# Adaptive-LayerNorm transformer block with gated cumulative token mixing and SwiGLU layers

A Trainium2 kernel in raw Bass, and a series of changes to it. Each change is traced through the code, then its result is given.

The kernel runs one block over 2048 tokens in four chunks of 512. Each chunk passes through a modulated LayerNorm, q/k/v projections, a running weighted average, a mixing SwiGLU layer and a feed-forward SwiGLU layer. The main loop walks eight blocks of eight hidden tiles, and the normalisation, projection and scan of later chunks are woven between those tiles at fixed tile numbers. The projections, the sums of squares and the SwiGLU layers multiply float32r high and low parts, and every hand-over of PSUM banks `tr_ps` follows the list `TRANSIT`: for the entry at index `n`, TensorE awaits `tr_free` at `n` before it writes and the reader awaits `tr_full` at `n + 1`. The five engine programs are written by hand and are ordered only by semaphores; several buffers share bytes, such as `sq_k` with `h_tok` and each `_raw` tensor with its `_lo` tensor.

## The inputs

The reference program's inputs, by name, type and shape:

~~~text
L0_attn_x: float32 [1, 2048, 256]
L0_attn_w_qkv: float32 [768, 256]
L0_attn_w_swiglu: float32 [2048, 256]
L0_attn_w_out: float32 [256, 1024]
L0_ffn_w_gate: float32 [1024, 256]
L0_ffn_w_up: float32 [1024, 256]
L0_ffn_w_down: float32 [256, 1024]
L0_c: float32 [1, 256]
L0_wmod: float32 [256, 1536]
~~~

## The kernel

This version passes the check below.

~~~python
import concourse.bass as bass
from concourse import mybir
from contextlib import ExitStack
P = 128
S, D, F = 2048, 256, 1024
CH = 512
NC = S // CH
TT = CH // P
KD = D // P
J = F // P
LN_EPS = 1e-05
RMS_EPS = 1.1920929e-07
CUM_EPS = 1e-06
GATE_MIN = 0.25
MIX, FFN = 0, 1
BLOCKS = [(MIX, 0)]
for _c in range(NC - 1):
    BLOCKS += [(MIX, _c + 1), (FFN, _c)]
BLOCKS.append((FFN, NC - 1))
NB = len(BLOCKS)
LN_EXP, SILU = "natural_log_exp_and_others", "silu_and_others"
LAG = 2
HS_SLOTS = LAG + 1
PROJECT_IN = {1: 2, 3: 3}
SCAN_IN = {0: 1, 2: 2, 4: 3}
SCAN_AT = {0: 3, 2: 1, 4: 1}
TRANSIT = [(w, 0) for w in "hkqvs"] + [(w, 1) for w in "hkqvs"]
for _b in range(1, NB + 1):
    _mix = BLOCKS[_b - 1][0] == MIX
    if _b in PROJECT_IN:
        TRANSIT += [("back", _b - 1)] + [(w, PROJECT_IN[_b]) for w in "hkq"]
        TRANSIT += [("x", BLOCKS[_b - 1][1])] * _mix + [("v", PROJECT_IN[_b])]
    else:
        TRANSIT += [("s", SCAN_IN.get(_b))] * (_b in SCAN_IN) + [("back", _b - 1)]
        TRANSIT += [("x", BLOCKS[_b - 1][1])] * _mix
PARTS = "kqv"
def turn(what, which):
    return TRANSIT.index((what, which))
def adaln_kernel(nc, x_d, c_d, wmod_d, wqkv_d, wmix_up_d, wmix_out_d, wffn_up_d, wffn_down_d, out_d):
    f32, f32r = mybir.dt.float32, mybir.dt.float32r
    ACT, ALU = mybir.ActivationFunctionType, mybir.AluOpType
    ctx = ExitStack()
    with ctx:
        at = [(nc.sbuf_base + 63) // 64 * 64]
        names = {}
        def place(name, shape, dt, offset=None):
            size = 4
            for n in shape[1:]:
                size *= n
            if offset is None:
                offset = at[0]
                at[0] += (size + 31) // 32 * 32
                assert at[0] <= nc.sbuf_usable_end, (name, at[0])
            names[name] = offset
            return nc.alloc_sbuf_tensor_at(name, shape, dt, offset=offset)
        def split_pair(name, shape):
            hi = place(name + "_hi", shape, f32r)
            lo = place(name + "_lo", shape, f32r)
            return hi, lo, place(name + "_raw", shape, f32, offset=names[name + "_lo"])
        wqkv_hi, wqkv_lo, wqkv_raw = split_pair("wqkv", [P, 3, KD, D])
        up_hi, up_lo, up_raw, down_hi, down_lo, down_raw = ([None, None] for _ in range(6))
        for layer, name in ((MIX, "mix"), (FFN, "ffn")):
            up_hi[layer], up_lo[layer], up_raw[layer] = split_pair(name + "_up", [P, J, KD, 2, P])
            down_hi[layer], down_lo[layer], down_raw[layer] = split_pair(name + "_down", [P, J, D])
        tok = place("tok", [P, NC, TT, D], f32)
        h_tok = place("h_tok", [P, TT, D], f32)
        hs_tok = place("hs_tok", [P, TT, D], f32)
        x2_tok = place("x2_tok", [P, TT, D], f32)
        out_fm = place("out_fm", [P, KD, CH], f32)
        x2_fm = place("x2_fm", [P, KD, CH], f32, offset=names["out_fm"])
        h_hi, h_lo = (place(n, [P, KD, CH], f32r) for n in ("h_hi", "h_lo"))
        y_hi, y_lo = (place(n, [P, KD, CH], f32r) for n in ("y_hi", "y_lo"))
        x2_hi, x2_lo = (place(n, [P, KD, CH], f32r) for n in ("x2_hi", "x2_lo"))
        q_fm, k_fm, v_fm = (place(n, [P, KD, CH], f32) for n in ("q_fm", "k_fm", "v_fm"))
        sq_q = place("sq_q", [P, KD, CH], f32, offset=names["hs_tok"])
        sq_k = place("sq_k", [P, KD, CH], f32, offset=names["h_tok"])
        sq_k0 = place("sq_k0", [P, KD, CH], f32, offset=names["x2_tok"])
        ss_hi, ss_lo = (place(n, [P, 2, CH], f32r) for n in ("ss_hi", "ss_lo"))
        hid = place("hid", [P, 2, CH], f32)
        hid_hi = place("hid_hi", [P, HS_SLOTS, CH], f32r)
        hid_lo = place("hid_lo", [P, HS_SLOTS, CH], f32r)
        wmod = place("wmod", [P, KD, 6 * D], f32, offset=names["hid_hi"])
        assert names["hid_lo"] == names["hid_hi"] + HS_SLOTS * CH * 4 and KD * 6 * D == 2 * HS_SLOTS * CH
        mod_scale, mod_shift, gate_tok = (place(n, [P, D], f32) for n in ("mod_scale", "mod_shift", "gate_tok"))
        ident = place("ident", [P, P], f32)
        ones_r = place("ones_r", [P, P], f32r)
        ones = place("ones", [P, P], f32, offset=names["x2_hi"])
        silu_c = place("silu_c", [P, KD], f32)
        silu_c_wide = place("silu_c_wide", [P, KD, P], f32, offset=names["x2_lo"])
        c_sb = place("c_sb", [P, KD], f32)
        cols = place("cols", [P, 6, KD], f32)
        col_t = place("col_t", [P, 2, KD], f32)
        stats = place("stats", [P, TT, 6], f32)
        mean_var = place("mean_var", [P, TT, 2], f32)
        rstd = place("rstd", [P, TT], f32)
        stats2 = place("stats2", [P, TT, 6], f32)
        mean_var2 = place("mean_var2", [P, TT, 2], f32)
        rstd2 = place("rstd2", [P, TT], f32)
        h_sum = place("h_sum", [P, TT], f32)
        h_rms = place("h_rms", [P, TT], f32)
        minus_half = place("minus_half", [P, TT], f32)
        one_col = place("one_col", [P, 1], f32)
        eps_col = place("eps_col", [P, 1], f32)
        carry = place("carry", [P, 2, KD], f32)
        def pb(name):
            return ctx.enter_context(nc.psum_tensor(name, [P, CH], f32))
        gate_ps = [pb(f"gate_ps{n}") for n in range(2)]
        up_ps = [pb(f"up_ps{n}") for n in range(2)]
        out_ps = [pb(f"out_ps{n}") for n in range(KD)]
        tr_ps = [pb(f"tr_ps{n}") for n in range(2)]
        r_q = sq_q[:, 0, :]
        def k_squares(c):
            return sq_k0 if c == 0 else sq_k
        def sem(name):
            return ctx.enter_context(nc.semaphore(name))
        c_in, wqkv_in = sem("c_in"), sem("wqkv_in")
        wmod_in = [sem(f"wmod_in{n}") for n in range(2)]
        tok_in = [sem(f"tok_in{n}") for n in range(NC)]
        up_in, down_in = ([sem(f"{n}_in{layer}") for layer in (MIX, FFN)] for n in ("up", "down"))
        consts, ident_ok, ones_ok = sem("consts"), sem("ident_ok"), sem("ones_ok")
        silu_c_ok, wide_ok = sem("silu_c_ok"), sem("wide_ok")
        mod_ps_ok, mod_ok, cols_ok = sem("mod_ps_ok"), sem("mod_ok"), sem("cols_ok")
        dve_step, pool_step, act_step = sem("dve_step"), sem("pool_step"), sem("act_step")
        wqkv_hi_ok, wqkv_lo_ok = sem("wqkv_hi_ok"), sem("wqkv_lo_ok")
        w_hi_ok, w_lo_ok = ([sem(f"{n}{layer}") for layer in (MIX, FFN)] for n in ("w_hi_ok", "w_lo_ok"))
        stats_ok, rstd_ok, norm_ok = sem("stats_ok"), sem("rstd_ok"), sem("norm_ok")
        h_ok, h_sum_ok, h_rms_ok, hs_ok = sem("h_ok"), sem("h_sum_ok"), sem("h_rms_ok"), sem("hs_ok")
        resid_ok = sem("resid_ok")
        tr_full = [sem(f"tr_full{n}") for n in range(2)]
        tr_free = [sem(f"tr_free{n}") for n in range(2)]
        h_hi_ok, h_lo_ok = sem("h_hi_ok"), sem("h_lo_ok")
        sq_ok, ss_ok, qkv_ok = sem("sq_ok"), sem("ss_ok"), sem("qkv_ok")
        rk_ok, rq_ok, kn_ok, qn_ok, w_ok, e_ok = (sem(n) for n in ("rk_ok", "rq_ok", "kn_ok", "qn_ok", "w_ok", "e_ok"))
        den_ok, ln_ok, guess_ok = sem("den_ok"), sem("ln_ok"), sem("guess_ok")
        y_ok, y_hi_ok, y_lo_ok = (sem(n) for n in ("y_ok", "y_hi_ok", "y_lo_ok"))
        gate_full, up_full, silu_ok, hid_ok, hid_hi_ok, hid_lo_ok, down_done = (
            sem(n) for n in ("gate_full", "up_full", "silu_ok", "hid_ok", "hid_hi_ok", "hid_lo_ok", "down_done"))
        out_taken, x2_ok, stats2_ok, rstd2_ok = sem("out_taken"), sem("x2_ok"), sem("stats2_ok"), sem("rstd2_ok")
        x2_fm_ok, x2_hi_ok, x2_lo_ok = sem("x2_fm_ok"), sem("x2_hi_ok"), sem("x2_lo_ok")
        final_ok, stored = sem("final_ok"), sem("stored")
        def sums_of_squares(engine, wait_ge, link, c):
            for n, (what, sq) in enumerate((("k", k_squares(c)), ("q", sq_q))):
                for f in range(KD):
                    wait_ge(tr_free[f], turn(what, c) + 1)
                if c >= 1:
                    wait_ge(tr_full[n], turn("s", c - 1) + 1)
                link(engine.tensor_tensor(sq[:, 0, :], sq[:, 0, :], sq[:, 1, :], ALU.add))
                link(engine.tensor_scalar(ss_hi[:, n, :], sq[:, 0, :], 1.0, 0.0, ALU.mult, ALU.add))
                engine.tensor_tensor(ss_lo[:, n, :], sq[:, 0, :], ss_hi[:, n, :].bitcast(f32), ALU.subtract).then_inc(ss_ok, 1)
        def y_low(engine, wait_ge, c):
            if c >= 1:
                wait_ge(up_full, J * (BLOCKS.index((MIX, c - 1)) + 1))
            for f in range(KD):
                wait_ge(y_hi_ok, KD * c + f + 1)
                engine.tensor_tensor(y_lo[:, f, :], v_fm[:, f, :], y_hi[:, f, :].bitcast(f32), ALU.subtract).then_inc(y_lo_ok, 1)
        block = ctx.enter_context(nc.Block())
        @block.sync
        def _(sp):
            sp.dma_start(c_sb[:, :], c_d).then_inc(c_in, 16)
            sp.dma_start(wmod[:, :, 0:2 * D], wmod_d[:, :, 0:2 * D]).then_inc(wmod_in[0], 16)
            tok_v = x_d.rearrange("a (c t p) d -> p (a c) t d", p=P, t=TT)
            sp.dma_start(tok[:, 0], tok_v[:, 0]).then_inc(tok_in[0], 16)
            sp.dma_start(wqkv_raw[:, :, :, :], wqkv_d).then_inc(wqkv_in, 16)
            sp.dma_start(wmod[:, :, 2 * D:6 * D], wmod_d[:, :, 2 * D:6 * D]).then_inc(wmod_in[1], 16)
            sp.dma_start(tok[:, 1], tok_v[:, 1]).then_inc(tok_in[1], 16)
            half = J // 2
            for n in range(2):
                sp.dma_start(up_raw[MIX][:, n * half:(n + 1) * half], wmix_up_d[:, n * half:(n + 1) * half]).then_inc(up_in[MIX], 16)
            sp.dma_start(down_raw[MIX][:, :, :], wmix_out_d).then_inc(down_in[MIX], 16)
            for n in range(2):
                sp.dma_start(up_raw[FFN][:, n * half:(n + 1) * half], wffn_up_d[:, n * half:(n + 1) * half]).then_inc(up_in[FFN], 16)
            sp.dma_start(down_raw[FFN][:, :, :], wffn_down_d).then_inc(down_in[FFN], 16)
            for c in range(2, NC):
                sp.dma_start(tok[:, c], tok_v[:, c]).then_inc(tok_in[c], 16)
            out_v = out_d.rearrange("a (c t p) d -> p (a c) t d", p=P, t=TT)
            for c in range(NC):
                for f in range(2):
                    sp.wait_ge(tr_free[f], turn("back", BLOCKS.index((FFN, c))) + 1)
                    sp.dma_start(out_v[:, c, 2 * f:2 * f + 2], tok[:, c, 2 * f:2 * f + 2]).then_inc(stored, 16)
            sp.wait_ge(stored, 16 * 2 * NC)
        @block.tensor
        def _(pe):
            def modulation():
                pe.wait_ge(wide_ok, KD)
                pe.wait_ge(wmod_in[0], 16)
                for k in range(KD):
                    last = nc.tensor.matmul(gate_ps[0][:, :], silu_c_wide[:, k, :], wmod[:, k, 0:2 * D], start=k == 0, stop=k == KD - 1)
                last.then_inc(mod_ps_ok, 1)
            def modulation_gate():
                pe.wait_ge(wmod_in[1], 16)
                for k in range(KD):
                    last = nc.tensor.matmul(gate_ps[1][:, 0:D], silu_c_wide[:, k, :], wmod[:, k, 2 * D:3 * D], start=k == 0, stop=k == KD - 1)
                last.then_inc(mod_ps_ok, 1)
            def modulation_columns():
                for m in range(2, 6):
                    for f in range(KD):
                        for k in range(KD):
                            col = m * D + f * P
                            last = nc.tensor.matmul(up_ps[0][:, m * KD + f:m * KD + f + 1], wmod[:, k, col:col + P],
                                                    silu_c[:, k:k + 1], start=k == 0, stop=k == KD - 1)
                last.then_inc(mod_ps_ok, 1)
            def transit_transpose(what, which, src):
                n = turn(what, which)
                for f in range(KD):
                    if n >= 1:
                        pe.wait_ge(tr_free[f], n)
                    for t in range(TT):
                        last = nc.tensor.transpose(tr_ps[f][:, t * P:(t + 1) * P], src[:, t, f * P:(f + 1) * P], ident[:, :])
                    last.then_inc(tr_full[f], 1)
            def transit_h(c):
                pe.wait_ge(hs_ok, c + 1)
                transit_transpose("h", c, hs_tok)
            def transit_x(c):
                pe.wait_ge(x2_ok, c + 1)
                transit_transpose("x", c, x2_tok)
            def transit_back(b):
                n = turn("back", b)
                pe.wait_ge(out_taken, KD * (b + 1))
                for g in range(2):
                    pe.wait_ge(tr_free[g], n)
                    for u in range(2):
                        for f in range(KD):
                            col = (u * KD + f) * P
                            tt = 2 * g + u
                            last = nc.tensor.transpose(tr_ps[g][:, col:col + P], out_fm[:, f, tt * P:(tt + 1) * P], ident[:, :])
                    last.then_inc(tr_full[g], 1)
            def project(what, c):
                part = PARTS.index(what)
                n = turn(what, c)
                if what == "k":
                    for f in range(KD):
                        pe.wait_ge(tr_free[f], turn("h", c) + 1)
                if c == 0:
                    pe.wait_ge(wqkv_lo_ok, part + 1)
                for f in range(KD):
                    pe.wait_ge(tr_free[f], n)
                    cols_f = slice(f * P, (f + 1) * P)
                    for k in range(KD):
                        nc.tensor.matmul(tr_ps[f][:, :], wqkv_hi[:, part, k, cols_f], h_hi[:, k, :], start=k == 0, stop=False)
                        nc.tensor.matmul(tr_ps[f][:, :], wqkv_hi[:, part, k, cols_f], h_lo[:, k, :], start=False, stop=False)
                        last = nc.tensor.matmul(tr_ps[f][:, :], wqkv_lo[:, part, k, cols_f], h_hi[:, k, :], start=False, stop=k == KD - 1)
                    last.then_inc(tr_full[f], 1)
            def sums(c):
                n = turn("s", c)
                for f in range(2):
                    pe.wait_ge(ss_ok, 2 * c + f + 1)
                    pe.wait_ge(tr_free[f], n)
                    nc.tensor.matmul(tr_ps[f][:, :], ones_r[:, :], ss_hi[:, f, :], start=True, stop=False)
                    nc.tensor.matmul(tr_ps[f][:, :], ones_r[:, :], ss_lo[:, f, :], start=False, stop=True).then_inc(tr_full[f], 1)
            def hidden_tile(t):
                b, j = divmod(t, J)
                layer, c = BLOCKS[b]
                src_hi, src_lo = (y_hi, y_lo) if layer == MIX else (x2_hi, x2_lo)
                if j == 0:
                    pe.wait_ge(y_lo_ok if layer == MIX else x2_lo_ok, KD * (c + 1))
                if c == 0:
                    pe.wait_ge(w_lo_ok[layer], 2 * j + 1)
                hi, lo = up_hi[layer], up_lo[layer]
                for which, bank, taken, full in ((1, gate_ps[t % 2], silu_ok, gate_full), (0, up_ps[t % 2], hid_ok, up_full)):
                    if t >= 2:
                        pe.wait_ge(taken, t - 1)
                    for k in range(KD):
                        nc.tensor.matmul(bank[:, :], hi[:, j, k, which, :], src_hi[:, k, :], start=k == 0, stop=False)
                        nc.tensor.matmul(bank[:, :], hi[:, j, k, which, :], src_lo[:, k, :], start=False, stop=False)
                        last = nc.tensor.matmul(bank[:, :], lo[:, j, k, which, :], src_hi[:, k, :], start=False, stop=k == KD - 1)
                    last.then_inc(full, 1)
            def down_tile(t):
                b, j = divmod(t, J)
                layer, c = BLOCKS[b]
                pe.wait_ge(hid_lo_ok, t + 1)
                if c == 0:
                    pe.wait_ge(w_lo_ok[layer], 2 * j + 2)
                if j == 0 and b >= 1:
                    pe.wait_ge(out_taken, KD * b)
                hi, lo = down_hi[layer], down_lo[layer]
                s = t % HS_SLOTS
                for f in range(KD):
                    cols_f = slice(f * P, (f + 1) * P)
                    nc.tensor.matmul(out_ps[f][:, :], hi[:, j, cols_f], hid_hi[:, s, :], start=j == 0, stop=False)
                    nc.tensor.matmul(out_ps[f][:, :], hi[:, j, cols_f], hid_lo[:, s, :], start=False, stop=False)
                    last = nc.tensor.matmul(out_ps[f][:, :], lo[:, j, cols_f], hid_hi[:, s, :], start=False, stop=j == J - 1)
                last.then_inc(down_done, 1)
            modulation()
            pe.wait_ge(ident_ok, 1)
            transit_h(0)
            modulation_gate()
            for what in "kqv":
                project(what, 0)
            pe.wait_ge(ones_ok, 1)
            sums(0)
            modulation_columns()
            pe.wait_ge(cols_ok, 1)
            for t in range(NB * J):
                b, j = divmod(t, J)
                hidden_tile(t)
                if t >= LAG:
                    down_tile(t - LAG)
                if b == 0:
                    if j == 0:
                        transit_h(1)
                    if 1 <= j < 4:
                        project("kqv"[j - 1], 1)
                    if j == 3:
                        sums(1)
                elif b in PROJECT_IN:
                    c = PROJECT_IN[b]
                    if j == 2:
                        transit_back(b - 1)
                    if j == 3:
                        transit_h(c)
                    if j in (4, 5):
                        project("kq"[j - 4], c)
                    if j == 6 and BLOCKS[b - 1][0] == MIX:
                        transit_x(BLOCKS[b - 1][1])
                    if j == 7:
                        project("v", c)
                elif b in SCAN_IN:
                    if j == 0:
                        sums(SCAN_IN[b])
                    if j == 4:
                        transit_back(b - 1)
                    if j == 7:
                        transit_x(BLOCKS[b - 1][1])
                else:
                    if j == 2:
                        transit_back(b - 1)
                    if j == 6 and BLOCKS[b - 1][0] == MIX:
                        transit_x(BLOCKS[b - 1][1])
            for t in range(NB * J - LAG, NB * J):
                down_tile(t)
            transit_back(NB - 1)
        @block.scalar
        def _(act):
            def take_h(c):
                n = turn("h", c)
                for f in range(KD):
                    act.wait_ge(tr_full[f], n + 1)
                    nc.scalar.activation(h_hi[:, f, :], tr_ps[f][:, :], ACT.Copy).then_inc(h_hi_ok, 1)
            def take_squares(what, c):
                dst, sq = (q_fm, sq_q) if what == "q" else (k_fm, k_squares(c))
                n = turn(what, c)
                if c >= 1 and what == "q":
                    act.wait_ge(y_ok, KD * c)
                if c >= 1 and what == "k":
                    act.wait_ge(y_ok, KD * c)
                    act.wait_ge(resid_ok, c + 1)
                for f in range(KD):
                    act.wait_ge(tr_full[f], n + 1)
                    nc.scalar.activation(dst[:, f, :], tr_ps[f][:, :], ACT.Copy).then_inc(qkv_ok, 1)
                    nc.scalar.activation(sq[:, f, :], tr_ps[f][:, :], ACT.Square).then_inc(tr_free[f], 1)
            def take_v(c):
                n = turn("v", c)
                if c >= 1:
                    act.wait_ge(y_lo_ok, KD * c)
                for f in range(KD):
                    act.wait_ge(tr_full[f], n + 1)
                    nc.scalar.activation(v_fm[:, f, :], tr_ps[f][:, :], ACT.Copy).then_inc(tr_free[f], 1)
            def rms_factors(c):
                n = turn("s", c)
                r_k = k_squares(c)[:, 0, :]
                for f, r, done in ((0, r_k, rk_ok), (1, r_q, rq_ok)):
                    act.wait_ge(tr_full[f], n + 1)
                    nc.scalar.activation(r, tr_ps[f][:, :], ACT.Ln, scale=1.0 / D, bias=eps_col[:, :]).then_inc(tr_free[f], 1)
                    act.wait_ge(tr_free[f], n + 1)
                    nc.scalar.activation(r, r, ACT.Exp, scale=-0.5).then_inc(done, 1)
            def exp_k(c):
                for f in range(KD):
                    act.wait_ge(kn_ok, KD * c + f + 1)
                    nc.scalar.activation(k_fm[:, f, :], k_fm[:, f, :], ACT.Exp).then_inc(w_ok, 1)
            def exp_q(c):
                for f in range(KD):
                    act.wait_ge(qn_ok, KD * c + f + 1)
                    nc.scalar.activation(q_fm[:, f, :], q_fm[:, f, :], ACT.Exp, scale=-1.0).then_inc(e_ok, 1)
            def recip_guess(c):
                for f in range(KD):
                    act.wait_ge(den_ok, KD * c + f + 1)
                    nc.scalar.activation(k_fm[:, f, :], q_fm[:, f, :], ACT.Ln).then_inc(ln_ok, 1)
                    act.wait_ge(ln_ok, KD * c + f + 1)
                    nc.scalar.activation(k_fm[:, f, :], k_fm[:, f, :], ACT.Exp, scale=-1.0).then_inc(guess_ok, 1)
            def y_high(c):
                if c >= 1:
                    act.wait_ge(up_full, J * (BLOCKS.index((MIX, c - 1)) + 1))
                for f in range(KD):
                    act.wait_ge(y_ok, KD * c + f + 1)
                    nc.scalar.activation(y_hi[:, f, :], v_fm[:, f, :], ACT.Copy).then_inc(y_hi_ok, 1)
            def h_squares(c):
                act.wait_ge(h_ok, c + 1)
                if c >= 1:
                    act.wait_ge(qn_ok, KD * c)
                for t in range(TT):
                    last = nc.scalar.activation(hs_tok[:, t, :], h_tok[:, t, :], ACT.Square, accum_out=h_sum[:, t:t + 1])
                last.then_inc(h_sum_ok, 1)
            def take_out(b):
                layer, c = BLOCKS[b]
                if b >= 1:
                    act.wait_ge(tr_full[1], turn("back", b - 1) + 1)
                    if BLOCKS[b - 1][0] == MIX:
                        act.wait_ge(x2_lo_ok, KD * (BLOCKS[b - 1][1] + 1))
                act.wait_ge(down_done, J * (b + 1))
                gate = cols[:, 2 if layer == MIX else 5, :]
                for f in range(KD):
                    nc.scalar.activation(out_fm[:, f, :], out_ps[f][:, :], ACT.Copy, scale=gate[:, f:f + 1]).then_inc(out_taken, 1)
            def take_x(c):
                n = turn("x", c)
                for f in range(KD):
                    act.wait_ge(tr_full[f], n + 1)
                    nc.scalar.activation(x2_fm[:, f, :], tr_ps[f][:, :], ACT.Identity, scale=cols[:, 4, f:f + 1],
                                         bias=cols[:, 3, f:f + 1]).then_inc(tr_free[f], 1)
                if c >= 1:
                    act.wait_ge(up_full, J * (BLOCKS.index((FFN, c - 1)) + 1))
                for f in range(KD):
                    act.wait_ge(tr_free[f], n + 1)
                    nc.scalar.activation(x2_hi[:, f, :], x2_fm[:, f, :], ACT.Copy).then_inc(x2_hi_ok, 1)
            def split_hi(layer, j):
                nc.scalar.activation(up_hi[layer][:, j], up_raw[layer][:, j], ACT.Copy).then_inc(w_hi_ok[layer], 1)
                nc.scalar.activation(down_hi[layer][:, j], down_raw[layer][:, j], ACT.Copy).then_inc(w_hi_ok[layer], 1)
            def silu_tile(t):
                act.wait_ge(gate_full, t + 1)
                if t >= 2:
                    act.wait_ge(hid_lo_ok, t - 1)
                nc.scalar.activation(hid[:, t % 2, :], gate_ps[t % 2][:, :], ACT.Silu).then_inc(silu_ok, 1)
            def hi_tile(t):
                act.wait_ge(hid_ok, t + 1)
                if t >= HS_SLOTS:
                    act.wait_ge(down_done, t - HS_SLOTS + 1)
                nc.scalar.activation(hid_hi[:, t % HS_SLOTS, :], hid[:, t % 2, :], ACT.Copy).then_inc(hid_hi_ok, 1)
            act.wait_ge(c_in, 16)
            nc.scalar.activation(silu_c[:, :], c_sb[:, :], ACT.Silu).then_inc(silu_c_ok, 1)
            nc.scalar.preload_act_table_set(LN_EXP)
            act.wait_ge(consts, 1)
            h_squares(0)
            act.wait_ge(wqkv_in, 16)
            for part in range(3):
                nc.scalar.activation(wqkv_hi[:, part], wqkv_raw[:, part], ACT.Copy).then_inc(wqkv_hi_ok, 1)
            take_h(0)
            take_squares("k", 0)
            take_squares("q", 0)
            take_v(0)
            rms_factors(0)
            exp_k(0)
            exp_q(0)
            act.wait_ge(up_in[MIX], 32)
            act.wait_ge(down_in[MIX], 16)
            for j in range(J // 2):
                split_hi(MIX, j)
            recip_guess(0)
            nc.scalar.preload_act_table_set(SILU)
            y_high(0)
            h_squares(1)
            for j in range(J // 2, J):
                split_hi(MIX, j)
            act.wait_ge(cols_ok, 1)
            for t in range(NB * J + 1):
                b, j = divmod(t, J)
                if t < NB * J:
                    silu_tile(t)
                if t >= 1:
                    hi_tile(t - 1)
                if b == NB:
                    break
                if b == 0:
                    if j == 0:
                        take_h(1)
                    if j in (1, 2):
                        take_squares("kq"[j - 1], 1)
                    if j == 3:
                        take_v(1)
                if b in SCAN_IN:
                    if j == SCAN_AT[b]:
                        nc.scalar.preload_act_table_set(LN_EXP)
                        rms_factors(SCAN_IN[b])
                    if j == SCAN_AT[b] + 1:
                        nc.scalar.preload_act_table_set(LN_EXP)
                        exp_k(SCAN_IN[b])
                        exp_q(SCAN_IN[b])
                    if j == SCAN_AT[b] + 3:
                        nc.scalar.preload_act_table_set(LN_EXP)
                        recip_guess(SCAN_IN[b])
                    if j in (SCAN_AT[b], SCAN_AT[b] + 1, SCAN_AT[b] + 3):
                        nc.scalar.preload_act_table_set(SILU)
                    if j == (7 if b == 0 else 6):
                        y_high(SCAN_IN[b])
                if b == 0:
                    continue
                if j == 0 and b - 1 in SCAN_IN and b >= 2:
                    take_x(BLOCKS[b - 2][1])
                if j == 1:
                    take_out(b - 1)
                if b == 1:
                    if j == 0:
                        act.wait_ge(up_in[FFN], 32)
                        act.wait_ge(down_in[FFN], 16)
                    split_hi(FFN, j)
                if b in PROJECT_IN:
                    c = PROJECT_IN[b]
                    if j == 2:
                        h_squares(c)
                    if j == 3:
                        take_h(c)
                    if j in (4, 5):
                        take_squares("kq"[j - 4], c)
                    if j == 7:
                        take_v(c)
                if b not in SCAN_IN and j == 6 and BLOCKS[b - 1][0] == MIX:
                    take_x(BLOCKS[b - 1][1])
            take_out(NB - 1)
        @block.vector
        def _(dve):
            steps = [0]
            def link(ins):
                steps[0] += 1
                ins.then_inc(dve_step, 1)
                dve.wait_ge(dve_step, steps[0])
            def token_stats(src, st, mv, done):
                for t in range(TT):
                    last = nc.vector.bn_stats(st[:, t, :], src[:, t, :])
                link(last)
                for t in range(TT):
                    last = nc.vector.bn_aggr(mv[:, t, :], st[:, t, :])
                last.then_inc(done, 1)
            def normalise(dst, src, mv, rs, rs_ok, n, done):
                dve.wait_ge(rs_ok, n)
                for t in range(TT):
                    last = nc.vector.tensor_scalar(dst[:, t, :], src[:, t, :], mv[:, t, 0:1], rs[:, t:t + 1], ALU.subtract, ALU.mult)
                last.then_inc(done, 1)
            def ln1_stats(c):
                dve.wait_ge(tok_in[c], 16)
                token_stats(tok[:, c], stats, mean_var, stats_ok)
            def ln1_normalise(c):
                dve.wait_ge(resid_ok, c)
                if c >= 2:
                    dve.wait_ge(kn_ok, KD * c)
                normalise(h_tok, tok[:, c], mean_var, rstd, rstd_ok, c + 1, norm_ok)
            def take_h(c):
                for f in range(KD):
                    dve.wait_ge(h_hi_ok, KD * c + f + 1)
                    nc.vector.tensor_tensor(h_lo[:, f, :], tr_ps[f][:, :], h_hi[:, f, :].bitcast(f32), ALU.subtract).then_inc(tr_free[f], 1)
            def k_norm(c):
                dve.wait_ge(rk_ok, c + 1)
                r_k = k_squares(c)[:, 0, :]
                for f in range(KD):
                    nc.vector.tensor_tensor(k_fm[:, f, :], k_fm[:, f, :], r_k, ALU.mult).then_inc(kn_ok, 1)
            def scan(c, f):
                dve.wait_ge(w_ok, KD * c + f + 1)
                link(nc.vector.tensor_tensor(v_fm[:, f, :], v_fm[:, f, :], k_fm[:, f, :], ALU.mult))
                link(nc.vector.tensor_tensor_scan(k_fm[:, f, :], one_col[:, :].to_broadcast([P, CH]), k_fm[:, f, :],
                                                  carry[:, 0, f:f + 1], ALU.mult, ALU.add))
                link(nc.vector.tensor_tensor_scan(v_fm[:, f, :], one_col[:, :].to_broadcast([P, CH]), v_fm[:, f, :],
                                                  carry[:, 1, f:f + 1], ALU.mult, ALU.add))
                nc.vector.tensor_copy(carry[:, 0, f:f + 1], k_fm[:, f, CH - 1:CH])
                link(nc.vector.tensor_copy(carry[:, 1, f:f + 1], v_fm[:, f, CH - 1:CH]))
            def denominator(c, f):
                dve.wait_ge(e_ok, KD * c + f + 1)
                nc.vector.scalar_tensor_tensor(out=q_fm[:, f, :], in0=q_fm[:, f, :], scalar=1.0, in1=k_fm[:, f, :],
                                               op0=ALU.add, op1=ALU.mult).then_inc(den_ok, 1)
            def reciprocal(c, f):
                dve.wait_ge(guess_ok, KD * c + f + 1)
                link(nc.vector.tensor_tensor(q_fm[:, f, :], q_fm[:, f, :], k_fm[:, f, :], ALU.mult))
                link(nc.vector.scalar_tensor_tensor(out=q_fm[:, f, :], in0=q_fm[:, f, :], scalar=-2.0, in1=k_fm[:, f, :],
                                                    op0=ALU.add, op1=ALU.mult))
                nc.vector.scalar_tensor_tensor(out=v_fm[:, f, :], in0=v_fm[:, f, :], scalar=-1.0, in1=q_fm[:, f, :],
                                               op0=ALU.mult, op1=ALU.mult).then_inc(y_ok, 1)
            def take_back(b):
                layer, c = BLOCKS[b]
                n = turn("back", b)
                if layer == MIX:
                    dve.wait_ge(resid_ok, c + 1)
                for g in range(2):
                    dve.wait_ge(tr_full[g], n + 1)
                    rows = tok[:, c, 2 * g:2 * g + 2, :].rearrange("p t d -> p (t d)")
                    nc.vector.tensor_tensor(rows, tr_ps[g][:, :], rows, ALU.add).then_inc(tr_free[g], 1)
                if layer == FFN:
                    return
                for g in range(2):
                    dve.wait_ge(tr_free[g], n + 1)
                token_stats(tok[:, c], stats2, mean_var2, stats2_ok)
                if c >= 1:
                    for f in range(KD):
                        dve.wait_ge(tr_full[f], turn("x", c - 1) + 1)
                normalise(x2_tok, tok[:, c], mean_var2, rstd2, rstd2_ok, c + 1, x2_ok)
            def take_x(c):
                for f in range(KD):
                    dve.wait_ge(x2_hi_ok, KD * c + f + 1)
                    nc.vector.tensor_tensor(x2_lo[:, f, :], x2_fm[:, f, :], x2_hi[:, f, :].bitcast(f32), ALU.subtract).then_inc(x2_lo_ok, 1)
            def mul_tile(t):
                dve.wait_ge(silu_ok, t + 1)
                dve.wait_ge(up_full, t + 1)
                nc.vector.tensor_tensor(hid[:, t % 2, :], up_ps[t % 2][:, :], hid[:, t % 2, :], ALU.mult).then_inc(hid_ok, 1)
            def lo_tile(t):
                dve.wait_ge(hid_hi_ok, t + 1)
                s = t % HS_SLOTS
                nc.vector.tensor_tensor(hid_lo[:, s, :], hid[:, t % 2, :], hid_hi[:, s, :].bitcast(f32), ALU.subtract).then_inc(hid_lo_ok, 1)
            nc.vector.memset(one_col[:, :], 1.0)
            nc.vector.memset(eps_col[:, :], RMS_EPS)
            nc.vector.memset(carry[:, 0, :], CUM_EPS)
            nc.vector.memset(carry[:, 1, :], 0.0)
            nc.vector.memset(ones_r[:, :].bitcast(f32), 1.0).then_inc(ones_ok, 1)
            link(nc.vector.memset(ones[:, :], 1.0))
            nc.vector.memset(minus_half[:, :], -0.5).then_inc(consts, 1)
            dve.wait_ge(silu_c_ok, 1)
            for k in range(KD):
                nc.vector.tensor_scalar(silu_c_wide[:, k, :], ones[:, :], silu_c[:, k:k + 1], None, ALU.mult).then_inc(wide_ok, 1)
            dve.wait_ge(tok_in[0], 16)
            token_stats(tok[:, 0], stats, mean_var, stats_ok)
            dve.wait_ge(mod_ps_ok, 1)
            nc.vector.tensor_copy(mod_shift[:, :], gate_ps[0][:, 0:D])
            link(nc.vector.tensor_scalar(mod_scale[:, :], gate_ps[0][:, D:2 * D], 1.0, None, ALU.add))
            normalise(h_tok, tok[:, 0], mean_var, rstd, rstd_ok, 1, norm_ok)
            dve.wait_ge(norm_ok, 1)
            wide = mod_scale[:, :].unsqueeze(1).to_broadcast([P, TT, D])
            link(nc.vector.tensor_tensor(h_tok[:, :, :], h_tok[:, :, :], wide, ALU.mult))
            wide = mod_shift[:, :].unsqueeze(1).to_broadcast([P, TT, D])
            nc.vector.tensor_tensor(h_tok[:, :, :], h_tok[:, :, :], wide, ALU.add).then_inc(h_ok, 1)
            dve.wait_ge(h_rms_ok, 1)
            for t in range(TT):
                last = nc.vector.tensor_scalar(hs_tok[:, t, :], h_tok[:, t, :], h_rms[:, t:t + 1], None, ALU.mult)
            last.then_inc(hs_ok, 1)
            for part in range(3):
                dve.wait_ge(wqkv_hi_ok, part + 1)
                nc.vector.tensor_tensor(wqkv_lo[:, part], wqkv_raw[:, part], wqkv_hi[:, part].bitcast(f32), ALU.subtract).then_inc(wqkv_lo_ok, 1)
            take_h(0)
            def gate_of(dst, src, tmp):
                link(nc.vector.tensor_scalar(tmp, src, 0.0, 2.0, ALU.is_ge, ALU.mult))
                link(nc.vector.tensor_scalar(dst, src, GATE_MIN, None, ALU.max))
                link(nc.vector.scalar_tensor_tensor(out=dst, in0=src, scalar=-1.0, in1=dst, op0=ALU.mult, op1=ALU.max))
                return nc.vector.scalar_tensor_tensor(out=dst, in0=tmp, scalar=-1.0, in1=dst, op0=ALU.add, op1=ALU.mult)
            dve.wait_ge(mod_ps_ok, 2)
            gate_of(gate_tok[:, :], gate_ps[1][:, 0:D], out_fm[:, 0, 0:D]).then_inc(mod_ok, 1)
            ln1_stats(1)
            sums_of_squares(nc.vector, dve.wait_ge, link, 0)
            ln1_normalise(1)
            k_norm(0)
            for f in range(KD):
                scan(0, f)
                denominator(0, f)
            dve.wait_ge(mod_ps_ok, 3)
            col_ps = up_ps[0][:, 0:6 * KD].rearrange("p (m f) -> p m f", f=KD)
            link(gate_of(cols[:, 2, :], col_ps[:, 2, :], col_t[:, 0, :]))
            link(gate_of(cols[:, 5, :], col_ps[:, 5, :], col_t[:, 1, :]))
            nc.vector.tensor_copy(cols[:, 3, :], col_ps[:, 3, :])
            nc.vector.tensor_scalar(cols[:, 4, :], col_ps[:, 4, :], 1.0, None, ALU.add).then_inc(cols_ok, 1)
            for f in range(KD):
                reciprocal(0, f)
            y_low(nc.vector, dve.wait_ge, 0)
            for t in range(NB * J + 1):
                b, j = divmod(t, J)
                if t < NB * J:
                    mul_tile(t)
                if t >= 1:
                    lo_tile(t - 1)
                if b == NB:
                    break
                if b in SCAN_IN:
                    c = SCAN_IN[b]
                    if b == 0 and j == 0:
                        take_h(c)
                    if b == 0 and j == 2:
                        sums_of_squares(nc.vector, dve.wait_ge, link, c)
                    if j == SCAN_AT[b]:
                        k_norm(c)
                    for f in range(KD):
                        if j == SCAN_AT[b] + 1 + f:
                            scan(c, f)
                            denominator(c, f)
                        if j == SCAN_AT[b] + 3:
                            reciprocal(c, f)
                if b == 0:
                    continue
                if j == 0 and b - 1 in SCAN_IN and b >= 2:
                    take_x(BLOCKS[b - 2][1])
                if b in PROJECT_IN:
                    if j == 0:
                        ln1_stats(PROJECT_IN[b])
                        ln1_normalise(PROJECT_IN[b])
                    if j == 3:
                        take_h(PROJECT_IN[b])
                if j == (6 if b in SCAN_IN else 2):
                    take_back(b - 1)
                if b not in SCAN_IN and j == 6 and BLOCKS[b - 1][0] == MIX:
                    take_x(BLOCKS[b - 1][1])
            take_back(NB - 1)
        @block.gpsimd
        def _(pool):
            steps = [0]
            def link(ins):
                steps[0] += 1
                ins.then_inc(pool_step, 1)
                pool.wait_ge(pool_step, steps[0])
            def power_of(dst, src, by, plus, done):
                link(nc.gpsimd.tensor_scalar(dst, src, by, plus, ALU.mult, ALU.add))
                nc.gpsimd.tensor_tensor(dst, dst, minus_half[:, :], ALU.pow).then_inc(done, 1)
            def token_rstd(c):
                pool.wait_ge(stats_ok, c + 1)
                power_of(rstd[:, :], mean_var[:, :, 1], 1.0, LN_EPS, rstd_ok)
            def token_rstd2(c):
                pool.wait_ge(stats2_ok, c + 1)
                power_of(rstd2[:, :], mean_var2[:, :, 1], 1.0, LN_EPS, rstd2_ok)
            def token_rms(c):
                pool.wait_ge(h_sum_ok, c + 1)
                power_of(h_rms[:, :], h_sum[:, :], 1.0 / D, RMS_EPS, h_rms_ok)
            def modulate(c):
                pool.wait_ge(norm_ok, c + 1)
                wide = mod_scale[:, :].unsqueeze(1).to_broadcast([P, TT, D])
                link(nc.gpsimd.tensor_tensor(h_tok[:, :, :], h_tok[:, :, :], wide, ALU.mult))
                wide = mod_shift[:, :].unsqueeze(1).to_broadcast([P, TT, D])
                nc.gpsimd.tensor_tensor(h_tok[:, :, :], h_tok[:, :, :], wide, ALU.add).then_inc(h_ok, 1)
            def scale_by_rms(c):
                pool.wait_ge(h_rms_ok, c + 1)
                for t in range(TT):
                    last = nc.gpsimd.tensor_scalar(hs_tok[:, t, :], h_tok[:, t, :], h_rms[:, t:t + 1], 0.0, ALU.mult, ALU.add)
                last.then_inc(hs_ok, 1)
            def residual(c):
                pool.wait_ge(mod_ok, 1)
                pool.wait_ge(hs_ok, c + 1)
                wide = gate_tok[:, :].unsqueeze(1).to_broadcast([P, TT, D])
                link(nc.gpsimd.tensor_tensor(h_tok[:, :, :], h_tok[:, :, :], wide, ALU.mult))
                nc.gpsimd.tensor_tensor(tok[:, c], tok[:, c], h_tok[:, :, :], ALU.add).then_inc(resid_ok, 1)
            def q_norm(c):
                pool.wait_ge(rq_ok, c + 1)
                for f in range(KD):
                    nc.gpsimd.tensor_tensor(q_fm[:, f, :], q_fm[:, f, :], r_q, ALU.mult).then_inc(qn_ok, 1)
            def split_lo(layer, j):
                pool.wait_ge(w_hi_ok[layer], 2 * j + 2)
                for hi, lo, raw in ((up_hi, up_lo, up_raw), (down_hi, down_lo, down_raw)):
                    nc.gpsimd.tensor_tensor(lo[layer][:, j], raw[layer][:, j], hi[layer][:, j].bitcast(f32), ALU.subtract).then_inc(w_lo_ok[layer], 1)
            link(nc.gpsimd.memset(ident[:, :], 0.0))
            nc.gpsimd.affine_select(out=ident[:, :], in_=ident[:, :], compare_op=ALU.not_equal, fill=1.0, base=0,
                                    pattern=[[-1, P]], channel_multiplier=1).then_inc(ident_ok, 1)
            pool.wait_ge(consts, 1)
            token_rstd(0)
            token_rms(0)
            residual(0)
            token_rstd(1)
            q_norm(0)
            for j in range(2):
                split_lo(MIX, j)
            modulate(1)
            split_lo(MIX, 2)
            token_rms(1)
            scale_by_rms(1)
            for j in range(3, J):
                split_lo(MIX, j)
            residual(1)
            for b in range(NB):
                if b in PROJECT_IN:
                    c = PROJECT_IN[b]
                    token_rstd(c)
                    modulate(c)
                    token_rms(c)
                    scale_by_rms(c)
                    if BLOCKS[b - 1][0] == MIX:
                        token_rstd2(BLOCKS[b - 1][1])
                    residual(c)
                    if b == 1:
                        for j in range(4):
                            split_lo(FFN, j)
                    sums_of_squares(nc.gpsimd, pool.wait_ge, link, c)
                    if b == 1:
                        for j in range(4, J):
                            split_lo(FFN, j)
                elif b in SCAN_IN:
                    q_norm(SCAN_IN[b])
                    y_low(nc.gpsimd, pool.wait_ge, SCAN_IN[b])
                if b not in PROJECT_IN and b >= 1 and BLOCKS[b - 1][0] == MIX:
                    token_rstd2(BLOCKS[b - 1][1])
def kernel(L0_attn_x, L0_attn_w_qkv, L0_attn_w_swiglu, L0_attn_w_out, L0_ffn_w_gate, L0_ffn_w_up, L0_ffn_w_down, L0_c, L0_wmod):
    import numpy as np
    import concourse.bacc as bacc
    from concourse.bass_utils import run_bass_kernel_spmd
    def lay(a, shape, order):
        return np.ascontiguousarray(np.asarray(a).reshape(shape).transpose(order))
    arrays = {
        "x": np.ascontiguousarray(L0_attn_x),
        "c": lay(L0_c, (KD, P), (1, 0)),
        "wmod": lay(L0_wmod, (KD, P, 6 * D), (1, 0, 2)),
        "wqkv": lay(np.asarray(L0_attn_w_qkv).reshape(3, D, D)[[1, 0, 2]], (3, D, KD, P), (3, 0, 2, 1)),
        "wmix_up": lay(L0_attn_w_swiglu, (2, J, P, KD, P), (4, 1, 3, 0, 2)),
        "wmix_out": lay(L0_attn_w_out, (D, J, P), (2, 1, 0)),
        "wffn_up": lay(np.stack([np.asarray(L0_ffn_w_up), np.asarray(L0_ffn_w_gate)]), (2, J, P, KD, P), (4, 1, 3, 0, 2)),
        "wffn_down": lay(L0_ffn_w_down, (D, J, P), (2, 1, 0)),
    }
    nc = bacc.Bacc("TRN2", target_bir_lowering=False, num_devices=1)
    f32 = mybir.dt.float32
    ins = [nc.dram_tensor(n, a.shape, f32, kind="ExternalInput").ap() for n, a in arrays.items()]
    out = nc.dram_tensor("out", (1, S, D), f32, kind="ExternalOutput").ap()
    adaln_kernel(nc, *ins, out)
    return run_bass_kernel_spmd(nc, [arrays], core_ids=[0]).results[0]["out"]
~~~

## The check

Each version is built for the chip and then run in the instruction-level simulator with its race detector on. The run must end, and the outputs must be finite and agree with the reference within bounds. A version can fail by a data race (a PSUM bank conflict among them), a semaphore race, a deadlock, NaN or inf, wrong values, a read of memory that it has not written, or a refusal by the build. The simulator fills memory that was never written with NaN and refuses most reads of bytes that still belong to an earlier tile.

## Change 1, to the kernel above

~~~diff
--- before.py
+++ after.py
@@ -730,7 +730,6 @@
             token_rstd(0)
             token_rms(0)
             residual(0)
-            token_rstd(1)
             q_norm(0)
             for j in range(2):
                 split_lo(MIX, j)
~~~

The change deletes the call `token_rstd(1)` that stands between `residual(0)` and `q_norm(0)` in the GpSimd program. Two things are to be checked: whether `rstd_ok` reaches the count that the `normalise` call inside `ln1_normalise(1)` waits for, and whether `rstd` holds the values of the chunk being normalised each time `normalise` reads it.

`rstd_ok` rises by one per `token_rstd` call. GpSimd now calls `token_rstd(0)`, and the next call is `token_rstd(2)` inside `for b in range(NB)`. VectorE enters `ln1_normalise(1)` after `ln1_stats(1)` and `sums_of_squares`, finds `resid_ok` at 1 from `residual(0)`, and then awaits `rstd_ok` at 2 while the count is 1.

Only `token_rstd(2)` could add the second count. GpSimd passes `q_norm(0)`, because `rq_ok` needs only the sums already issued, and parks in `split_lo(MIX, 0)` on `w_hi_ok[MIX]` at 2 with the count at 0. ScalarE issues `split_hi(MIX, 0)` behind `exp_k(0)`, which awaits `kn_ok` at 1. That count comes from `k_norm(0)`, which VectorE issues behind `ln1_normalise(1)`. The circle runs VectorE, GpSimd, ScalarE, VectorE.

For the values, chunk 0 reads its own `rstd` at count 1. Chunk 1's variance is never turned into `rstd`, and count 2 would stand for chunk 2. The closed wait comes first, so that wrong read never starts.

Verdict: it deadlocks.

Result: the version deadlocked.

~~~text
DeadlockException: Deadlock detected!
simulate(): machine quiescent with 32 timeline(s) still parked — deadlock:
  core 0 I-129: parked on SemWait { wait: SyncWait { sync_type: semaphore, id: 139, ant_name: Some("tr_free0"), wait_mode: sem_ge_imm, wait_value: Some(20), wait_reg: None }, receive_overhead_ns: 0 }
  core 0 I-1989: parked on SemWait { wait: SyncWait { sync_type: semaphore, id: 148, ant_name: Some("kn_ok"), wait_mode: sem_ge_imm, wait_value: Some(1), wait_reg: None }, receive_overhead_ns: 8 }
  core 0 I-1991: parked on DeviceAcquire { device: Engine { engine: Activation, component: WAIT_STAGE }, role: OTHER, parts: DeviceParts { mask: 65535, mode: 0 } }
  core 0 I-1993: parked on DeviceAcquire { device: Engine { engine: Activation, component: WAIT_STAGE }, role: OTHER, parts: DeviceParts { mask: 65535, mode: 0 } }
[cut]
~~~

## Change 2, to the kernel above

~~~diff
--- before.py
+++ after.py
@@ -162,11 +162,11 @@
             sp.dma_start(tok[:, 0], tok_v[:, 0]).then_inc(tok_in[0], 16)
             sp.dma_start(wqkv_raw[:, :, :, :], wqkv_d).then_inc(wqkv_in, 16)
             sp.dma_start(wmod[:, :, 2 * D:6 * D], wmod_d[:, :, 2 * D:6 * D]).then_inc(wmod_in[1], 16)
-            sp.dma_start(tok[:, 1], tok_v[:, 1]).then_inc(tok_in[1], 16)
             half = J // 2
             for n in range(2):
                 sp.dma_start(up_raw[MIX][:, n * half:(n + 1) * half], wmix_up_d[:, n * half:(n + 1) * half]).then_inc(up_in[MIX], 16)
             sp.dma_start(down_raw[MIX][:, :, :], wmix_out_d).then_inc(down_in[MIX], 16)
+            sp.dma_start(tok[:, 1], tok_v[:, 1]).then_inc(tok_in[1], 16)
             for n in range(2):
                 sp.dma_start(up_raw[FFN][:, n * half:(n + 1) * half], wffn_up_d[:, n * half:(n + 1) * half]).then_inc(up_in[FFN], 16)
             sp.dma_start(down_raw[FFN][:, :, :], wffn_down_d).then_inc(down_in[FFN], 16)
@@ -523,13 +523,12 @@
                 for t in range(TT):
                     last = nc.vector.tensor_scalar(dst[:, t, :], src[:, t, :], mv[:, t, 0:1], rs[:, t:t + 1], ALU.subtract, ALU.mult)
                 last.then_inc(done, 1)
-            def ln1_stats(c):
+            def ln1(c):
                 dve.wait_ge(tok_in[c], 16)
+                if c >= 1:
+                    dve.wait_ge(kn_ok, KD * c)
+                    dve.wait_ge(resid_ok, c)
                 token_stats(tok[:, c], stats, mean_var, stats_ok)
-            def ln1_normalise(c):
-                dve.wait_ge(resid_ok, c)
-                if c >= 2:
-                    dve.wait_ge(kn_ok, KD * c)
                 normalise(h_tok, tok[:, c], mean_var, rstd, rstd_ok, c + 1, norm_ok)
             def take_h(c):
                 for f in range(KD):
@@ -626,19 +625,18 @@
                 return nc.vector.scalar_tensor_tensor(out=dst, in0=tmp, scalar=-1.0, in1=dst, op0=ALU.add, op1=ALU.mult)
             dve.wait_ge(mod_ps_ok, 2)
             gate_of(gate_tok[:, :], gate_ps[1][:, 0:D], out_fm[:, 0, 0:D]).then_inc(mod_ok, 1)
-            ln1_stats(1)
             sums_of_squares(nc.vector, dve.wait_ge, link, 0)
-            ln1_normalise(1)
             k_norm(0)
-            for f in range(KD):
-                scan(0, f)
-                denominator(0, f)
+            ln1(1)
             dve.wait_ge(mod_ps_ok, 3)
             col_ps = up_ps[0][:, 0:6 * KD].rearrange("p (m f) -> p m f", f=KD)
             link(gate_of(cols[:, 2, :], col_ps[:, 2, :], col_t[:, 0, :]))
             link(gate_of(cols[:, 5, :], col_ps[:, 5, :], col_t[:, 1, :]))
             nc.vector.tensor_copy(cols[:, 3, :], col_ps[:, 3, :])
             nc.vector.tensor_scalar(cols[:, 4, :], col_ps[:, 4, :], 1.0, None, ALU.add).then_inc(cols_ok, 1)
+            for f in range(KD):
+                scan(0, f)
+                denominator(0, f)
             for f in range(KD):
                 reciprocal(0, f)
             y_low(nc.vector, dve.wait_ge, 0)
@@ -670,8 +668,7 @@
                     take_x(BLOCKS[b - 2][1])
                 if b in PROJECT_IN:
                     if j == 0:
-                        ln1_stats(PROJECT_IN[b])
-                        ln1_normalise(PROJECT_IN[b])
+                        ln1(PROJECT_IN[b])
                     if j == 3:
                         take_h(PROJECT_IN[b])
                 if j == (6 if b in SCAN_IN else 2):
@@ -730,15 +727,16 @@
             token_rstd(0)
             token_rms(0)
             residual(0)
-            token_rstd(1)
             q_norm(0)
             for j in range(2):
                 split_lo(MIX, j)
+            token_rstd(1)
+            for j in range(2, 4):
+                split_lo(MIX, j)
             modulate(1)
-            split_lo(MIX, 2)
             token_rms(1)
             scale_by_rms(1)
-            for j in range(3, J):
+            for j in range(4, J):
                 split_lo(MIX, j)
             residual(1)
             for b in range(NB):
~~~

The change merges `ln1_stats` and `ln1_normalise` into `ln1`, issues the `tok[:, 1]` load later, and reorders `scan(0, f)`, the `cols` work, `token_rstd(1)` and `modulate(1)`. Two things are to be checked: whether `normalise` overwrites `h_tok` only after its earlier readers finish, and whether `token_rstd(1)`, behind two `split_lo` calls, can run without anything VectorE issues after `ln1(1)`.

Chunk 0's `h_tok` is read by `h_squares(0)`, by VectorE's scaling into `hs_tok`, and by `residual(0)`. The scaling awaits `h_rms_ok`, which follows `h_sum_ok`; `residual(0)` awaits `hs_ok` at 1, and its closing add raises `resid_ok`. So `resid_ok` at 1 in `ln1(1)` stands for all three. From chunk 1 on, `sq_k` lies in the same bytes: it is filled after `resid_ok` reaches `c + 1` and last read by `k_norm(c)`. `ln1(2)` and `ln1(3)` await `kn_ok` at 4 and 6, two per chunk, which covers those reads.

`split_lo(MIX, 0)` and `split_lo(MIX, 1)` await `w_hi_ok[MIX]` at 2 and 4. ScalarE's first four `split_hi` calls stand before `recip_guess(0)` and behind `exp_k(0)` and `exp_q(0)`. Those need `k_norm(0)`, issued before `ln1(1)`, and `q_norm(0)`, already issued by GpSimd. `token_rstd(1)` itself needs `stats_ok` at 2, raised inside `ln1(1)` before its wait on `rstd_ok`. The next two `split_lo` calls need 6 and 8, exactly what four `split_hi` calls give.

Verdict: it passes the check.

Result: the version passed the check.

## Change 3, to the kernel above

~~~diff
--- before.py
+++ after.py
@@ -23,7 +23,7 @@
 HS_SLOTS = LAG + 1
 PROJECT_IN = {1: 2, 3: 3}
 SCAN_IN = {0: 1, 2: 2, 4: 3}
-SCAN_AT = {0: 3, 2: 1, 4: 1}
+SCAN_AT = {0: 2, 2: 1, 4: 1}
 TRANSIT = [(w, 0) for w in "hkqvs"] + [(w, 1) for w in "hkqvs"]
 for _b in range(1, NB + 1):
     _mix = BLOCKS[_b - 1][0] == MIX
@@ -122,7 +122,8 @@
         mod_ps_ok, mod_ok, cols_ok = sem("mod_ps_ok"), sem("mod_ok"), sem("cols_ok")
         dve_step, pool_step, act_step = sem("dve_step"), sem("pool_step"), sem("act_step")
         wqkv_hi_ok, wqkv_lo_ok = sem("wqkv_hi_ok"), sem("wqkv_lo_ok")
-        w_hi_ok, w_lo_ok = ([sem(f"{n}{layer}") for layer in (MIX, FFN)] for n in ("w_hi_ok", "w_lo_ok"))
+        w_hi_ok = [sem(f"w_hi_ok{layer}") for layer in (MIX, FFN)]
+        w_lo_ok = [[sem(f"w_lo_ok{layer}_{j}") for j in range(J)] for layer in (MIX, FFN)]
         stats_ok, rstd_ok, norm_ok = sem("stats_ok"), sem("rstd_ok"), sem("norm_ok")
         h_ok, h_sum_ok, h_rms_ok, hs_ok = sem("h_ok"), sem("h_sum_ok"), sem("h_rms_ok"), sem("hs_ok")
         resid_ok = sem("resid_ok")
@@ -147,6 +148,10 @@
                 link(engine.tensor_tensor(sq[:, 0, :], sq[:, 0, :], sq[:, 1, :], ALU.add))
                 link(engine.tensor_scalar(ss_hi[:, n, :], sq[:, 0, :], 1.0, 0.0, ALU.mult, ALU.add))
                 engine.tensor_tensor(ss_lo[:, n, :], sq[:, 0, :], ss_hi[:, n, :].bitcast(f32), ALU.subtract).then_inc(ss_ok, 1)
+        def split_lo(engine, wait_ge, layer, j):
+            wait_ge(w_hi_ok[layer], 2 * j + 2)
+            for hi, lo, raw in ((up_hi, up_lo, up_raw), (down_hi, down_lo, down_raw)):
+                engine.tensor_tensor(lo[layer][:, j], raw[layer][:, j], hi[layer][:, j].bitcast(f32), ALU.subtract).then_inc(w_lo_ok[layer][j], 1)
         def y_low(engine, wait_ge, c):
             if c >= 1:
                 wait_ge(up_full, J * (BLOCKS.index((MIX, c - 1)) + 1))
@@ -254,7 +259,7 @@
                 if j == 0:
                     pe.wait_ge(y_lo_ok if layer == MIX else x2_lo_ok, KD * (c + 1))
                 if c == 0:
-                    pe.wait_ge(w_lo_ok[layer], 2 * j + 1)
+                    pe.wait_ge(w_lo_ok[layer][j], 1)
                 hi, lo = up_hi[layer], up_lo[layer]
                 for which, bank, taken, full in ((1, gate_ps[t % 2], silu_ok, gate_full), (0, up_ps[t % 2], hid_ok, up_full)):
                     if t >= 2:
@@ -269,7 +274,7 @@
                 layer, c = BLOCKS[b]
                 pe.wait_ge(hid_lo_ok, t + 1)
                 if c == 0:
-                    pe.wait_ge(w_lo_ok[layer], 2 * j + 2)
+                    pe.wait_ge(w_lo_ok[layer][j], 2)
                 if j == 0 and b >= 1:
                     pe.wait_ge(out_taken, KD * b)
                 hi, lo = down_hi[layer], down_lo[layer]
@@ -298,9 +303,11 @@
                 if b == 0:
                     if j == 0:
                         transit_h(1)
-                    if 1 <= j < 4:
-                        project("kqv"[j - 1], 1)
-                    if j == 3:
+                    if j == 1:
+                        project("k", 1)
+                        project("q", 1)
+                    if j == 2:
+                        project("v", 1)
                         sums(1)
                 elif b in PROJECT_IN:
                     c = PROJECT_IN[b]
@@ -461,9 +468,10 @@
                 if b == 0:
                     if j == 0:
                         take_h(1)
-                    if j in (1, 2):
-                        take_squares("kq"[j - 1], 1)
-                    if j == 3:
+                    if j == 1:
+                        take_squares("k", 1)
+                        take_squares("q", 1)
+                    if j == 2:
                         take_v(1)
                 if b in SCAN_IN:
                     if j == SCAN_AT[b]:
@@ -665,6 +673,8 @@
                         if j == SCAN_AT[b] + 3:
                             reciprocal(c, f)
                 if b == 0:
+                    if j < 4:
+                        split_lo(nc.vector, dve.wait_ge, MIX, j + 4)
                     continue
                 if j == 0 and b - 1 in SCAN_IN and b >= 2:
                     take_x(BLOCKS[b - 2][1])
@@ -719,10 +729,6 @@
                 pool.wait_ge(rq_ok, c + 1)
                 for f in range(KD):
                     nc.gpsimd.tensor_tensor(q_fm[:, f, :], q_fm[:, f, :], r_q, ALU.mult).then_inc(qn_ok, 1)
-            def split_lo(layer, j):
-                pool.wait_ge(w_hi_ok[layer], 2 * j + 2)
-                for hi, lo, raw in ((up_hi, up_lo, up_raw), (down_hi, down_lo, down_raw)):
-                    nc.gpsimd.tensor_tensor(lo[layer][:, j], raw[layer][:, j], hi[layer][:, j].bitcast(f32), ALU.subtract).then_inc(w_lo_ok[layer], 1)
             link(nc.gpsimd.memset(ident[:, :], 0.0))
             nc.gpsimd.affine_select(out=ident[:, :], in_=ident[:, :], compare_op=ALU.not_equal, fill=1.0, base=0,
                                     pattern=[[-1, P]], channel_multiplier=1).then_inc(ident_ok, 1)
@@ -732,14 +738,13 @@
             residual(0)
             token_rstd(1)
             q_norm(0)
-            for j in range(2):
-                split_lo(MIX, j)
+            split_lo(nc.gpsimd, pool.wait_ge, MIX, 0)
             modulate(1)
-            split_lo(MIX, 2)
+            split_lo(nc.gpsimd, pool.wait_ge, MIX, 1)
+            split_lo(nc.gpsimd, pool.wait_ge, MIX, 2)
             token_rms(1)
             scale_by_rms(1)
-            for j in range(3, J):
-                split_lo(MIX, j)
+            split_lo(nc.gpsimd, pool.wait_ge, MIX, 3)
             residual(1)
             for b in range(NB):
                 if b in PROJECT_IN:
@@ -753,11 +758,11 @@
                     residual(c)
                     if b == 1:
                         for j in range(4):
-                            split_lo(FFN, j)
+                            split_lo(nc.gpsimd, pool.wait_ge, FFN, j)
                     sums_of_squares(nc.gpsimd, pool.wait_ge, link, c)
                     if b == 1:
                         for j in range(4, J):
-                            split_lo(FFN, j)
+                            split_lo(nc.gpsimd, pool.wait_ge, FFN, j)
                 elif b in SCAN_IN:
                     q_norm(SCAN_IN[b])
                     y_low(nc.gpsimd, pool.wait_ge, SCAN_IN[b])
~~~

The change starts chunk 1's scan one tile earlier, gives each weight tile its own `w_lo_ok` semaphore, and moves `split_lo` of MIX tiles 4 to 7 to VectorE. Two things are to be checked: whether `sums_of_squares`, `sums(1)`, `rms_factors(1)` and `k_norm(1)` can all complete at `j == 2` without a circular wait, and whether `w_lo_ok[layer][j]` covers the `up_lo` and `down_lo` that TensorE reads.

With `SCAN_AT[0]` at 2, ScalarE takes the k and q squares of chunk 1 at `j == 1`, raising `tr_free` to 7 and 8. VectorE's `sums_of_squares` at `j == 2` awaits just those, plus `tr_full` at 5 from `sums(0)`, and lifts `ss_ok` to 4. TensorE's `project("v", 1)` needs `tr_free` at 8; ScalarE's `take_v(1)` answers with 9, and `sums(1)` then has `ss_ok` and `tr_free`. `rms_factors(1)` awaits `tr_full` at 10 from it and raises `rk_ok` to 2. `k_norm(1)` stands behind `sums_of_squares` on VectorE, so each step needs only earlier ones.

Each tile's `split_lo` runs on one engine, `up_lo` first and `down_lo` second. The Trainium skill's page "PSUM — Partial Sum Buffer" calls the VectorE and GpSimd queues strict FIFO, so count 1 means `up_lo` and count 2 both, as `hidden_tile` and `down_tile` await. VectorE's tiles 4 to 7 need `w_hi_ok[MIX]` up to 16, all raised before ScalarE's loop, and are split at `j` 0 to 3, ahead of TensorE's tiles 4 to 7.

Verdict: it passes the check.

Result: the version passed the check.

## Change 4, on top of change 3

~~~diff
--- before.py
+++ after.py
@@ -486,7 +486,7 @@
                         recip_guess(SCAN_IN[b])
                     if j in (SCAN_AT[b], SCAN_AT[b] + 1, SCAN_AT[b] + 3):
                         nc.scalar.preload_act_table_set(SILU)
-                    if j == (7 if b == 0 else 6):
+                    if j == SCAN_AT[b] + 4:
                         y_high(SCAN_IN[b])
                 if b == 0:
                     continue
@@ -662,7 +662,7 @@
                     c = SCAN_IN[b]
                     if b == 0 and j == 0:
                         take_h(c)
-                    if b == 0 and j == 2:
+                    if b == 0 and j == 1:
                         sums_of_squares(nc.vector, dve.wait_ge, link, c)
                     if j == SCAN_AT[b]:
                         k_norm(c)
~~~

The change issues `y_high` at `SCAN_AT[b] + 4` in every scan block and chunk 1's VectorE `sums_of_squares` at `j == 1`. Two things are to be checked: whether the `up_full` count awaited in `y_high(1)` can be reached without a later ScalarE instruction, and whether the `tr_free` counts awaited in `sums_of_squares` can be reached without a later VectorE instruction.

`y_high(1)` now follows `silu_tile(6)` and `hi_tile(5)` on ScalarE and awaits `up_full` at 8, raised by `hidden_tile(7)`. That tile needs `silu_ok` at 6 and `hid_ok` at 6, which `silu_tile(5)` and VectorE's `mul_tile(5)` give. `down_tile(4)`, ahead of it on TensorE, needs `hid_lo_ok` at 5, fed by `hi_tile(4)`; and `w_lo_ok[MIX][7]` is raised by VectorE at `j == 3`. Nothing later on ScalarE is needed. Its `y_ok` counts 3 and 4 come from `reciprocal` at `j == 5`. In blocks 2 and 4 the call moves to `j == 5`, where `up_full` at 16 and 32 belongs to finished earlier blocks.

`sums_of_squares` at `j == 1` awaits `tr_free` at 7 and 8 from `take_squares`, which ScalarE also issues at `j == 1`. Those need `y_ok` at 2, `resid_ok` at 2 from GpSimd, and TensorE's k and q projections. The k projection awaits `tr_free` at 6, raised by VectorE's `take_h(1)` at `j == 0`; the q projection awaits 7 from ScalarE. Every VectorE contribution precedes `sums_of_squares`.

Verdict: it passes the check.

Result: the version passed the check.

## Change 5, on top of change 2

~~~diff
--- before.py
+++ after.py
@@ -162,6 +162,7 @@
             sp.dma_start(tok[:, 0], tok_v[:, 0]).then_inc(tok_in[0], 16)
             sp.dma_start(wqkv_raw[:, :, :, :], wqkv_d).then_inc(wqkv_in, 16)
             sp.dma_start(wmod[:, :, 2 * D:6 * D], wmod_d[:, :, 2 * D:6 * D]).then_inc(wmod_in[1], 16)
+            sp.dma_start(tok[:, 1], tok_v[:, 1]).then_inc(tok_in[1], 16)
             half = J // 2
             for n in range(2):
                 sp.dma_start(up_raw[MIX][:, n * half:(n + 1) * half], wmix_up_d[:, n * half:(n + 1) * half]).then_inc(up_in[MIX], 16)
@@ -446,9 +447,9 @@
             recip_guess(0)
             nc.scalar.preload_act_table_set(SILU)
             y_high(0)
-            h_squares(1)
             for j in range(J // 2, J):
                 split_hi(MIX, j)
+            h_squares(1)
             act.wait_ge(cols_ok, 1)
             for t in range(NB * J + 1):
                 b, j = divmod(t, J)
~~~

The change adds a `tok[:, 1]` load on `tok_in[1]` before the `up_raw[MIX]` loads and moves `h_squares(1)` behind the second group of `split_hi(MIX, j)` calls. Two things are to be checked: whether every DMA write to `tok[:, 1]` has landed once `tok_in[1]` reaches 16, and whether `h_squares(1)` can still supply the `h_sum_ok` count that `token_rms(1)` awaits.

The version it starts from already loads `tok[:, 1]` after `down_raw[MIX]`, and that line stays. The sync engine thus issues two loads into the same bytes, each adding 16 to `tok_in[1]`, with three weight loads and no `wait_ge` between them. The Trainium skill's page "DMA: Bandwidth & Descriptors" states that one queue and engine do not order two DMAs' writes; only waiting on the first one's full semaphore count does. The second write of `tok[:, 1]` is therefore unordered against the first.

Both copies carry equal bytes, yet a chip can be harmed too. `ln1(1)` awaits 16 while the loads make 32, so eight engines that have posted twice satisfy it with the other engines' rows missing. `residual(1)` later adds into `tok[:, 1]` in place, and a late second load would erase that sum. The two loads collide before either reader matters.

`h_squares(1)` awaits `h_ok` at 2 from `modulate(1)`, which needs `w_hi_ok[MIX]` at 8 from the first four `split_hi` calls. The second group contains no wait, so `h_sum_ok` reaches 2.

Verdict: it fails with a data race.

Result: the version failed with a data race.

~~~text
RaceCondition: Single-core race (core 0)
WRITE(tok_64) without proper synchronization with prior op WRITE(tok_64) that updates tok_in1 to 16, but this WRITE only waited on tok_in1 >= 0. Both are SDMA packets (numbered per (queue, engine) ring, over the whole run, in the order their producers registered them): prior is packets on HWDGE queue of SP (qSPDynamicHW) engines 0,1,2,3,4,5,6,7,8,9,10,11,12,13,14,15 (#5 on engine 0); current is packets on HWDGE queue of SP (qSPDynamicHW) engines 0,1,2,3,4,5,6,7,8,9,10,11,12,13,14,15 (#9 on engine 0): same ring (engine 0), but no packet from #5 up to (not including) #9 carries DMB or WB, and a  [cut]
[cut]
~~~

## Change 6, on top of change 2

~~~diff
--- before.py
+++ after.py
@@ -446,9 +446,9 @@
             recip_guess(0)
             nc.scalar.preload_act_table_set(SILU)
             y_high(0)
-            h_squares(1)
             for j in range(J // 2, J):
                 split_hi(MIX, j)
+            h_squares(1)
             act.wait_ge(cols_ok, 1)
             for t in range(NB * J + 1):
                 b, j = divmod(t, J)
@@ -730,13 +730,11 @@
             q_norm(0)
             for j in range(2):
                 split_lo(MIX, j)
-            token_rstd(1)
-            for j in range(2, 4):
-                split_lo(MIX, j)
             modulate(1)
+            split_lo(MIX, 2)
             token_rms(1)
             scale_by_rms(1)
-            for j in range(4, J):
+            for j in range(3, J):
                 split_lo(MIX, j)
             residual(1)
             for b in range(NB):
~~~

The change moves `h_squares(1)` behind the second group of `split_hi(MIX, j)` calls, removes GpSimd's `token_rstd(1)`, and places `modulate(1)` before `split_lo(MIX, 2)`. Two things are to be checked: whether `h_squares(1)` and the GpSimd calls around `token_rms(1)` can proceed without waiting on each other in a circle, and whether `rstd_ok` reaches the count that `normalise` awaits in `ln1(1)`.

On GpSimd, `modulate(1)` stands behind `split_lo` of MIX tiles 0 and 1, which need `w_hi_ok[MIX]` at 4, and `split_lo(MIX, 2)` needs 6. The first four `split_hi` calls give 8 before `recip_guess(0)`. `h_squares(1)` awaits `h_ok` at 2 from `modulate(1)`, and `token_rms(1)` awaits `h_sum_ok` at 2 from `h_squares(1)`. The `split_hi` calls now in front of it contain no wait. These dependencies run one way and form no circle among themselves.

`rstd_ok` rises once per `token_rstd` call. `token_rstd(0)` makes it 1, and the next call in GpSimd's program is `token_rstd(2)`, inside `for b in range(NB)`. VectorE's `ln1(1)` raises `stats_ok` to 2 and then, in `normalise`, awaits `rstd_ok` at 2. GpSimd clears the two `split_lo` calls and parks in `modulate(1)` on `norm_ok` at 2, with the count at 1. The second `norm_ok` count is raised by that same parked `normalise`, and `token_rstd(2)` lies behind `modulate(1)`. VectorE and GpSimd each hold the count the other awaits, and ScalarE stalls behind them in `recip_guess(0)` for `den_ok`.

Verdict: it deadlocks.

Result: the version deadlocked.

~~~text
DeadlockException: Deadlock detected!
simulate(): machine quiescent with 41 timeline(s) still parked — deadlock:
  core 0 I-129: parked on SemWait { wait: SyncWait { sync_type: semaphore, id: 139, ant_name: Some("tr_free0"), wait_mode: sem_ge_imm, wait_value: Some(20), wait_reg: None }, receive_overhead_ns: 0 }
  core 0 I-2007: parked on SemWait { wait: SyncWait { sync_type: semaphore, id: 152, ant_name: Some("den_ok"), wait_mode: sem_ge_imm, wait_value: Some(1), wait_reg: None }, receive_overhead_ns: 8 }
  core 0 I-2009: parked on DeviceAcquire { device: Engine { engine: Activation, component: WAIT_STAGE }, role: OTHER, parts: DeviceParts { mask: 65535, mode: 0 } }
  core 0 I-2011: parked on DeviceAcquire { device: Engine { engine: Activation, component: WAIT_STAGE }, role: OTHER, parts: DeviceParts { mask: 65535, mode: 0 } }
[cut]
~~~
